# A change to a kernel

A Trainium2 kernel in Tile for eight cores. Each change is traced through the code before it is run; then its result is given, and at the end why.

## The reference

~~~python
import numpy as np
import jax
import jax.numpy as jnp
def _softmax(x, axis=-1):
    return jax.nn.softmax(x, axis=axis)
def _gelu(x):
    return jax.nn.gelu(x, approximate=True)
def _silu(x):
    return jax.nn.silu(x)
def _sigmoid(x):
    return jax.nn.sigmoid(x)
def _layernorm(x, axis=-1, eps=1e-05):
    m = jnp.mean(x, axis=axis, keepdims=True)
    v = jnp.var(x, axis=axis, keepdims=True)
    return (x - m) / jnp.sqrt(v + eps)
def _scatter_add(tgt, idx, src, axis=0):
    return tgt.at[idx].add(src)
def _segment_sum(src, seg, n):
    return jax.ops.segment_sum(src, seg, n)
kernel_name = 'mk_macaron_d1_jaxref_r8_f296b4'
def setup_float32(seed: int=0):
    np.random.seed(seed)
    _w = jnp.asarray
    def _L0_attn_setup():
        import jax, jax.numpy as jnp
        import numpy as np
        B, S, D = (4, 512, 128)
        H, HD = (16, 64)
        EPS = 1e-06
        def _feature_map(t):
            return jax.nn.elu(t) + 1.0
        key = jax.random.key(0)
        ks = jax.random.split(key, 9)
        sd = 1.0 / np.sqrt(D)
        x = jax.random.normal(ks[0], (B, S, D), dtype=jnp.float32)
        wq = jax.random.normal(ks[1], (D, H, HD), dtype=jnp.float32) * sd
        bq = jnp.zeros((H, HD), dtype=jnp.float32)
        wk = jax.random.normal(ks[2], (D, H, HD), dtype=jnp.float32) * sd
        bk = jnp.zeros((H, HD), dtype=jnp.float32)
        wv = jax.random.normal(ks[3], (D, H, HD), dtype=jnp.float32) * sd
        bv = jnp.zeros((H, HD), dtype=jnp.float32)
        wo = jax.random.normal(ks[4], (H, HD, D), dtype=jnp.float32) * (1.0 / np.sqrt(H * HD))
        bo = jnp.zeros((D,), dtype=jnp.float32)
        return {'x': x, 'wq': wq, 'bq': bq, 'wk': wk, 'bk': bk, 'wv': wv, 'bv': bv, 'wo': wo, 'bo': bo}
    _L0_attn_in = _L0_attn_setup()
    def _L0_ffn_setup():
        import jax, jax.numpy as jnp
        import numpy as np
        TOP_K = 2
        TEMP = 0.9
        EPS = 1e-05
        B, S, D, F, E = (2, 256, 128, 512, 8)
        def _moe_forward(x, gate_w, gate_b, w1, b1, w2, b2, ln_g, ln_b):
            logits = (x @ gate_w + gate_b) / TEMP
            topk_vals, topk_idx = jax.lax.top_k(logits, TOP_K)
            keep = jax.nn.one_hot(topk_idx, E, dtype=jnp.bool_).any(-2)
            masked = jnp.where(keep, logits, -jnp.inf)
            gate_probs = jax.nn.softmax(masked, axis=-1)
            h = jnp.einsum('bsd,edf->bsef', x, w1) + b1
            h = jax.nn.gelu(h, approximate=False)
            expert_out = jnp.einsum('bsef,efd->bsed', h, w2) + b2
            out = jnp.einsum('bse,bsed->bsd', gate_probs, expert_out)
            mu = out.mean(-1, keepdims=True)
            var = out.var(-1, keepdims=True)
            out = (out - mu) / jnp.sqrt(var + EPS) * ln_g + ln_b
            return out
        key = jax.random.key(0)
        ks = jax.random.split(key, 4)
        scale_in = 1.0 / np.sqrt(D)
        scale_ff = 1.0 / np.sqrt(F)
        return {'x': jax.random.normal(ks[0], (B, S, D), jnp.float32), 'gate_w': jax.random.normal(ks[1], (D, E), jnp.float32) * scale_in, 'gate_b': jnp.zeros((E,), jnp.float32), 'w1': jax.random.normal(ks[2], (E, D, F), jnp.float32) * scale_in, 'b1': jnp.zeros((E, F), jnp.float32), 'w2': jax.random.normal(ks[3], (E, F, D), jnp.float32) * scale_ff, 'b2': jnp.zeros((E, D), jnp.float32), 'ln_g': jnp.ones((D,), jnp.float32), 'ln_b': jnp.zeros((D,), jnp.float32)}
    _L0_ffn_in = _L0_ffn_setup()
    _d = {'L0_attn_x': _L0_attn_in['x'], 'L0_attn_wq': _L0_attn_in['wq'], 'L0_attn_bq': _L0_attn_in['bq'], 'L0_attn_wk': _L0_attn_in['wk'], 'L0_attn_bk': _L0_attn_in['bk'], 'L0_attn_wv': _L0_attn_in['wv'], 'L0_attn_bv': _L0_attn_in['bv'], 'L0_attn_wo': _L0_attn_in['wo'], 'L0_attn_bo': _L0_attn_in['bo'], 'L0_ffn_gate_w': _L0_ffn_in['gate_w'], 'L0_ffn_gate_b': _L0_ffn_in['gate_b'], 'L0_ffn_w1': _L0_ffn_in['w1'], 'L0_ffn_b1': _L0_ffn_in['b1'], 'L0_ffn_w2': _L0_ffn_in['w2'], 'L0_ffn_b2': _L0_ffn_in['b2'], 'L0_ffn_ln_g': _L0_ffn_in['ln_g'], 'L0_ffn_ln_b': _L0_ffn_in['ln_b']}
    _x0 = _d['L0_attn_x']
    _d['L0_attn_x'] = jax.random.normal(jax.random.fold_in(jax.random.key(0), 1), (4, 512, 128), dtype=_x0.dtype)
    del _x0
    return _d
def reference_float32(L0_attn_x, L0_attn_wq, L0_attn_bq, L0_attn_wk, L0_attn_bk, L0_attn_wv, L0_attn_bv, L0_attn_wo, L0_attn_bo, L0_ffn_gate_w, L0_ffn_gate_b, L0_ffn_w1, L0_ffn_b1, L0_ffn_w2, L0_ffn_b2, L0_ffn_ln_g, L0_ffn_ln_b):
    def _L0_attn_ref(x, wq, bq, wk, bk, wv, bv, wo, bo):
        import jax, jax.numpy as jnp
        import numpy as np
        B, S, D = (4, 512, 128)
        H, HD = (16, 64)
        EPS = 1e-06
        def _feature_map(t):
            return jax.nn.elu(t) + 1.0
        q = jnp.einsum('nsf,fhd->nshd', x, wq) + bq
        k = jnp.einsum('nsf,fhd->nshd', x, wk) + bk
        v = jnp.einsum('nsf,fhd->nshd', x, wv) + bv
        qm = _feature_map(q)
        km = _feature_map(k)
        kv = jnp.einsum('nshd,nshm->nhmd', km, v)
        z = 1.0 / (jnp.einsum('nlhd,nhd->nlh', qm, jnp.sum(km, axis=1)) + EPS)
        y = jnp.einsum('nlhd,nhmd,nlh->nlhm', qm, kv, z)
        out = jnp.einsum('nlhm,hmf->nlf', y, wo) + bo
        return out
    def _L0_ffn_ref(x, gate_w, gate_b, w1, b1, w2, b2, ln_g, ln_b):
        import jax, jax.numpy as jnp
        import numpy as np
        TOP_K = 2
        TEMP = 0.9
        EPS = 1e-05
        B, S, D, F, E = (2, 256, 128, 512, 8)
        def _moe_forward(x, gate_w, gate_b, w1, b1, w2, b2, ln_g, ln_b):
            logits = (x @ gate_w + gate_b) / TEMP
            topk_vals, topk_idx = jax.lax.top_k(logits, TOP_K)
            keep = jax.nn.one_hot(topk_idx, E, dtype=jnp.bool_).any(-2)
            masked = jnp.where(keep, logits, -jnp.inf)
            gate_probs = jax.nn.softmax(masked, axis=-1)
            h = jnp.einsum('bsd,edf->bsef', x, w1) + b1
            h = jax.nn.gelu(h, approximate=False)
            expert_out = jnp.einsum('bsef,efd->bsed', h, w2) + b2
            out = jnp.einsum('bse,bsed->bsd', gate_probs, expert_out)
            mu = out.mean(-1, keepdims=True)
            var = out.var(-1, keepdims=True)
            out = (out - mu) / jnp.sqrt(var + EPS) * ln_g + ln_b
            return out
        return _moe_forward(x, gate_w, gate_b, w1, b1, w2, b2, ln_g, ln_b)
    x = L0_attn_x
    x = x + 0.5 * _L0_ffn_ref(_layernorm(x, axis=-1), L0_ffn_gate_w, L0_ffn_gate_b, L0_ffn_w1, L0_ffn_b1, L0_ffn_w2, L0_ffn_b2, L0_ffn_ln_g, L0_ffn_ln_b)
    x = x + _L0_attn_ref(_layernorm(x, axis=-1), L0_attn_wq, L0_attn_bq, L0_attn_wk, L0_attn_bk, L0_attn_wv, L0_attn_bv, L0_attn_wo, L0_attn_bo)
    x = x + 0.5 * _L0_ffn_ref(_layernorm(x, axis=-1), L0_ffn_gate_w, L0_ffn_gate_b, L0_ffn_w1, L0_ffn_b1, L0_ffn_w2, L0_ffn_b2, L0_ffn_ln_g, L0_ffn_ln_b)
    return x
_drawn_inputs = setup_float32
def setup_float32(seed=0):
    import zlib
    import numpy as np
    out = dict(_drawn_inputs(seed))
    spreads = {'L0_attn_bq': (0.0, 0.8),
     'L0_attn_bk': (0.0, 0.8),
     'L0_attn_bv': (0.0, 0.1),
     'L0_attn_bo': (0.0, 0.1),
     'L0_ffn_gate_b': (0.0, 0.1),
     'L0_ffn_b1': (0.0, 0.1),
     'L0_ffn_b2': (0.0, 0.1),
     'L0_ffn_ln_g': (1.0, 0.2),
     'L0_ffn_ln_b': (0.0, 0.1)}
    factors = {'L0_attn_wq': 2.949, 'L0_attn_wk': 2.846}
    for name, (base, spread) in spreads.items():
        noise = np.random.default_rng([zlib.crc32(name.encode()), seed]).standard_normal(out[name].shape)
        drawn = base * np.exp(spread * noise) if base else spread * noise
        out[name] = jnp.asarray(drawn.astype(out[name].dtype))
    for name, factor in factors.items():
        out[name] = (out[name] * factor).astype(out[name].dtype)
    return out
def setup_inputs():
    return {k: jnp.asarray(v).astype(jnp.bfloat16) for k, v in setup_float32(0).items()}
def reference(**inputs):
    out = reference_float32(**{k: v.astype(jnp.float32) for k, v in inputs.items()})
    return jax.tree.map(lambda v: v.astype(jnp.bfloat16), out)
~~~

## The kernel

This version passes the check below.

~~~python
import concourse.bass as bass
from concourse import mybir
from concourse.libnrt import get_dma_mask_from_physical, logical_to_physical_core_id
AF = mybir.ActivationFunctionType
OP = mybir.AluOpType
BF = mybir.dt.bfloat16
F32 = mybir.dt.float32
ET = mybir.EngineType
EPS_LN = 1e-5
EPS_Z = 1e-6
TEMP = 0.9
NE = 8
def input_shard_spec():
    return {"L0_attn_x": ("core_a", ("core_b", "hbm"), None), "L0_attn_wo": (("core_b", "hbm"), None, None)}
def _route(arm, rank):
    lg = arm.logical
    node = arm.node_id_4
    me = logical_to_physical_core_id(lg, node, trn_type="TRN2")
    dst = logical_to_physical_core_id(lg - lg % 8 + rank, node, trn_type="TRN2")
    mask = get_dma_mask_from_physical(me, dst)
    return dict(pid=dst % 8, routing_id=arm.pa.rid, dma_engine_mask=mask), bin(mask).count("1")
def kernel(tc, ins, outs):
    nc = tc.nc
    V, S, G, T = nc.vector, nc.scalar, nc.gpsimd, nc.tensor
    out = outs[0]
    ins = {k: v[tuple(slice(None) for _ in v.shape)] for k, v in ins.items()}
    nosync = mybir.DependencyInfo(mybir.DependencyClass.NoSync, mybir.DependencyReason.DATA)
    def behind(i, after):
        tc.add_manual_dep(i.ins, after.ins.name, nosync, reason="issue order")
    with (
        tc.sbuf_pool(name="const", bufs=1) as cp,
        tc.sbuf_pool(name="work", bufs=4) as wp,
        tc.sbuf_pool(name="small", bufs=6) as sp,
        tc.psum_pool(name="big", bufs=4) as pbig,
        tc.psum_pool(name="py", bufs=2) as py,
        tc.psum_pool(name="pf", bufs=1) as pf,
        tc.psum_pool(name="pm", bufs=1) as pm,
    ):
        def row_bc(ap, n, p=128):
            return ap.rearrange("(o d) -> o d", o=1).to_broadcast([p, n])
        def ctile(shape, dt, name):
            return cp.tile(shape, dt, name=name)
        x0 = ctile([128, 2, 128], BF, "x0")
        w1s = ctile([128, NE, 512], BF, "w1s")
        w1 = ctile([128, NE, 512], BF, "w1")
        w2 = ctile([128, NE, 4, 128], BF, "w2")
        gwb = ctile([128, 8], BF, "gwb")
        gbt = ctile([128, 8], BF, "gbt")
        b2sb = ctile([8, 128], BF, "b2sb")
        lng_b = ctile([128, 128], BF, "lng_b")
        lnb_b = ctile([128, 128], BF, "lnb_b")
        bo_b = ctile([128, 128], BF, "bo_b")
        bq_r = ctile([64, 128], BF, "bq_r")
        mone = ctile([128, 1], F32, "mone")
        bkv = ctile([128, 512], BF, "bkv")
        wk = ctile([128, 1024], BF, "wk")
        wv = ctile([128, 1024], BF, "wv")
        wq = ctile([128, 1024], BF, "wq")
        wo = ctile([128, 2, 128], BF, "wo")
        wtile = ctile([128, 512], BF, "wtile")
        idf = ctile([128, 128], F32, "idf")
        idb = ctile([128, 128], BF, "idb")
        mt = ctile([128, 128], BF, "mt")
        mhalf = ctile([128, 1], F32, "mhalf")
        xn = ctile([128, 4, 128], F32, "xn")
        ones = ctile([128, 128], BF, "ones")
        dum = ctile([128, 1], F32, "dum")
        gw = ctile([128, 8], F32, "gw")
        gp = ctile([128, 128], F32, "gp")
        lnb_h = ctile([128, 128], F32, "lnb_h")
        ind = ctile([64, 4, 128], BF, "ind")
        selz = ctile([16, 8, 2, 64], BF, "selz")
        ksb = ctile([128, 2, 8, 16], BF, "ksb")
        kvp = ctile([128, 2, 4, 136], BF, "kvp")
        kvr = ctile([128, 2, 4, 136], BF, "kvr")
        w2s = ctile([128, 2, 2, 128], BF, "w2s")
        gath = ctile([128, 2, 4, 256], BF, "gath")
        x1 = ctile([128, 2, 128], F32, "x1")
        x2 = ctile([128, 2, 128], F32, "x2")
        x1b = ctile([128, 2, 128], F32, "x1b")
        xo = ctile([128, 2, 128], BF, "xo")
        xaT = ctile([128, 2, 128], BF, "xaT")
        km = ctile([128, 2, 1024], BF, "km")
        vv = ctile([128, 2, 1024], BF, "vv")
        qm = ctile([128, 2, 8, 128], BF, "qm")
        qz = ctile([128, 2, 8, 128], BF, "qz")
        W2 = ctile([128, 2, 8, 128], BF, "W2")
        P = nc.sync
        late = [G.memset(bkv[:], 1.0), G.memset(bq_r[:], 1.0)]
        def ld_w1(e):
            P.dma_start(out=w1s[:, e:e + 2], in_=ins["L0_ffn_w1"][e:e + 2].rearrange("e d f -> d e f"))
        def ld_w2(e):
            P.dma_start(out=w2[:, e:e + 2], in_=ins["L0_ffn_w2"][e:e + 2].rearrange("e (p j) d -> p e j d", j=4))
        for b in range(2):
            (P, G)[b].dma_start(out=x0[:, b], in_=ins["L0_attn_x"][b].rearrange("(q t) d -> t q d", t=2))
        ld_w1(0)
        P.dma_start(out=w1[127:128], in_=ins["L0_ffn_b1"].rearrange("(o e) f -> o e f", o=1))
        ld_w1(2)
        ld_w2(0)
        ld_w1(4)
        ld_w2(2)
        ld_w1(6)
        ld_w2(4)
        P.dma_start(out=b2sb[:], in_=ins["L0_ffn_b2"])
        ld_w2(6)
        P.dma_start(out=lng_b[:], in_=row_bc(ins["L0_ffn_ln_g"], 128))
        P.dma_start(out=lnb_b[:], in_=row_bc(ins["L0_ffn_ln_b"], 128))
        P.dma_start(out=wk[:], in_=ins["L0_attn_wk"].rearrange("f h d -> f (h d)"))
        P.dma_start(out=bkv[0:33:32], in_=ins["L0_attn_bk"].rearrange("(a h) d -> a (h d)", a=2))
        P.dma_start(out=bkv[64:97:32], in_=ins["L0_attn_bv"].rearrange("(a h) d -> a (h d)", a=2))
        P.dma_start(out=wv[:], in_=ins["L0_attn_wv"].rearrange("f h d -> f (h d)"))
        P.dma_start(out=bo_b[:], in_=row_bc(ins["L0_attn_bo"], 128))
        P.dma_start(out=wq[:], in_=ins["L0_attn_wq"].rearrange("f h d -> f (h d)"))
        bq_f = ins["L0_attn_bq"].rearrange("(c t) d -> c (t d)", t=2)
        P.dma_start(out=bq_r[0:4, :], in_=bq_f[0:4])
        P.dma_start(out=bq_r[32:36, :], in_=bq_f[4:8])
        P.dma_start(out=wo[:], in_=ins["L0_attn_wo"].rearrange("(c t) m f -> (t m) c f", t=2))
        class Blk:
            pass
        last_pow = [None]
        def rstd(mv):
            ve = sp.tile([128, 1], F32, name="ve")
            V.tensor_scalar(ve[:], mv[:, 1:2], EPS_LN, None, op0=OP.add)
            r = sp.tile([128, 1], F32, name="rstd")
            last_pow[0] = G.tensor_tensor(r[:], ve[:], mhalf[:], op=OP.pow)
            return r
        def stats(xap):
            st = sp.tile([128, 6], F32, name="st")
            V.bn_stats(st[:], xap)
            mv = sp.tile([128, 2], F32, name="mv")
            V.bn_aggr(mv[:], st[:])
            return mv, rstd(mv)
        def prep(e, act):
            ps = pbig.tile([128, 512], F32, name="big")
            T.matmul(ps[:], mt[:], w1s[:, e, :], start=True, stop=True)
            if act:
                S.copy(w1[0:127, e], ps[0:127])
            else:
                V.tensor_copy(w1[0:127, e], ps[0:127])
        def normed(*a):
            run(normed_steps(*a))
        def normed_steps(k, i, xb, mv, r):
            V.tensor_scalar(xn[:, i, 0:127], xb[:, 0:127], mv[:, 0:1], r[:], op0=OP.subtract, op1=OP.mult)
            yield
            k.tp = pm.tile([128, 128], F32, name="m")
            T.transpose(k.tp[:], xn[:, i], idf[:])
            k.xT = wp.tile([128, 128], BF, name="xT")
            V.tensor_copy(k.xT[:], k.tp[:])
            k.xTf = wp.tile([128, 128], F32, name="xTf")
            S.copy(k.xTf[:], k.tp[:])
            yield
        def gates(k, pool, name):
            lg = pool.tile([128, 8], F32, name=name)
            T.matmul(lg[:], k.xTf[:], gw[:], start=True, stop=True)
            yield
            mx = sp.tile([128, 8], F32, name="mx")
            V.max(mx[:], lg[:])
            nb = sp.tile([128, 1], F32, name="nb")
            V.tensor_scalar(nb[:], mx[:, 0:1], mx[:, 1:2], -0.5 / TEMP, op0=OP.add, op1=OP.mult)
            kh = sp.tile([128, 8], F32, name="kh")
            V.tensor_scalar(kh[:], lg[:], mx[:, 1:2], 0.5, op0=OP.is_ge, op1=OP.mult)
            th = sp.tile([128, 8], F32, name="th")
            S.activation(th[:], lg[:], AF.Tanh, scale=1.0 / TEMP, bias=nb[:])
            yield
            k.p = sp.tile([128, 8], F32, name="p")
            V.scalar_tensor_tensor(k.p[:], th[:], 1.0, kh[:], op0=OP.add, op1=OP.mult)
            k.acc = wp.tile([128, 128], F32, name="acc")
            yield
        def gates2(ka, kb):
            bc = lambda ap: ap.to_broadcast([128, 2, 8])
            lg = pm.tile([128, 2, 8], F32, name="m")
            for i, k in enumerate((ka, kb)):
                T.matmul(lg[:, i], k.xTf[:], gw[:], start=True, stop=True, skip_group_check=True)
            u = sp.tile([128, 2, 8], F32, name="u2")
            V.tensor_copy(u[:], lg[:])
            yield
            mx = sp.tile([128, 2, 8], F32, name="mx2")
            for i in range(2):
                V.max(mx[:, i], u[:, i])
            t2 = sp.tile([128, 2, 8], F32, name="t2")
            V.tensor_tensor(t2[:], u[:], bc(mx[:, :, 1:2]), op=OP.subtract)
            t1 = sp.tile([128, 2, 8], F32, name="t1")
            V.tensor_tensor(t1[:], u[:], bc(mx[:, :, 0:1]), op=OP.subtract)
            w = sp.tile([128, 2, 8], F32, name="w2")
            V.tensor_tensor(w[:], t1[:], t2[:], op=OP.add)
            th = sp.tile([128, 2, 8], F32, name="th2")
            S.activation(th[:], w[:], AF.Tanh, scale=0.5 / TEMP)
            kh = sp.tile([128, 2, 8], F32, name="kh2")
            V.tensor_scalar(kh[:], t2[:], 0.0, 0.5, op0=OP.is_ge, op1=OP.mult)
            yield
            p = sp.tile([128, 2, 8], F32, name="p2")
            V.scalar_tensor_tensor(p[:], th[:], 1.0, kh[:], op0=OP.add, op1=OP.mult)
            for i, k in enumerate((ka, kb)):
                k.p = p[:, i]
                k.acc = wp.tile([128, 128], F32, name="acc")
            yield
        def up(k, e):
            k.h = getattr(k, "h", {})
            hps = pbig.tile([128, 4, 128], F32, name="big")
            for j in range(4):
                T.matmul(hps[:, j], w1[:, e, :].rearrange("d (p j) -> d j p", j=4)[:, j, :], k.xT[:], start=True, stop=True, skip_group_check=True)
            k.h[e] = wp.tile([128, 4, 128], BF, name="hT")
            return S.activation(k.h[e][:], hps[:], AF.Gelu)
        def dmm(k, e, big=False):
            y = pbig.tile([128, 128], F32, name="big") if big else py.tile([128, 128], F32, name="y")
            for j in range(4):
                T.matmul(y[:], k.h[e][:, j], w2[:, e, j], start=(j == 0), stop=(j == 3))
            return y
        def dacc(k, e, first, y):
            if first:
                V.tensor_scalar(k.acc[:], y[:], k.p[:, e:e + 1], None, op0=OP.mult)
            else:
                V.scalar_tensor_tensor(k.acc[:], y[:], k.p[:, e:e + 1], k.acc[:], op0=OP.mult, op1=OP.add)
        def down(k, e, first, big=False):
            dacc(k, e, first, dmm(k, e, big))
        def pT(k, pool=pm, name="m", act=False):
            ptp = pool.tile([8, 128], F32, name=name)
            T.transpose(ptp[:], k.p[:], idf[:])
            k.pT = sp.tile([8, 128], BF, name="pT")
            (S.copy if act else V.tensor_copy)(k.pT[:], ptp[:])
        def bmm(k):
            yb = pf.tile([128, 128], F32, name="f")
            T.matmul(yb[:], k.pT[:], b2sb[:], start=True, stop=True)
            return yb
        def bias2(k):
            V.tensor_tensor(k.acc[:], bmm(k)[:], k.acc[:], op=OP.add)
        def finish(k, xres, dst):
            xb2 = wp.tile([128, 128], F32, name="xb2")
            G.tensor_tensor(xb2[:], xres, lnb_h[:], op=OP.add)
            st = sp.tile([128, 6], F32, name="st")
            V.bn_stats(st[:], k.acc[:])
            yield
            mv = sp.tile([128, 2], F32, name="mv")
            V.bn_aggr(mv[:], st[:])
            yield
            r = rstd(mv)
            t = wp.tile([128, 128], F32, name="t")
            V.scalar_tensor_tensor(t[:], k.acc[:], mv[:, 0:1], gp[:], op0=OP.subtract, op1=OP.mult)
            yield
            V.scalar_tensor_tensor(dst, t[:], r[:], xb2[:], op0=OP.mult, op1=OP.add)
            yield
        def finish_off(k, xres, dst):
            xb2 = wp.tile([128, 128], F32, name="xb2")
            G.tensor_tensor(xb2[:], xres, lnb_h[:], op=OP.add)
            st = sp.tile([128, 6], F32, name="st")
            V.bn_stats(st[:], k.acc[:])
            yield
            mv = sp.tile([128, 2], F32, name="mv")
            V.bn_aggr(mv[:], st[:])
            yield
            r = rstd(mv)
            yield
            nmr = sp.tile([128, 1], F32, name="nmr")
            V.tensor_scalar(nmr[:], mv[:, 0:1], r[:], -1.0, op0=OP.mult, op1=OP.mult)
            t = wp.tile([128, 128], F32, name="t")
            S.activation(t[:], k.acc[:], AF.Identity, scale=r[:], bias=nmr[:])
            G.tensor_tensor(t[:], t[:], gp[:], op=OP.mult)
            G.tensor_tensor(dst, t[:], xb2[:], op=OP.add)
            yield
        def ln2(b):
            st = sp.tile([128, 6], F32, name="st")
            V.bn_stats(st[:], x1[:, b])
            G.tensor_tensor(x1b[:, b], x1[:, b], bo_b[:], op=OP.add)
            yield
            mv = sp.tile([128, 2], F32, name="mv")
            V.bn_aggr(mv[:], st[:])
            yield
            r = rstd(mv)
            yield
            xnb = wp.tile([128, 128], BF, name="xnb")
            V.tensor_scalar(xnb[:], x1[:, b], mv[:, 0:1], r[:], op0=OP.subtract, op1=OP.mult)
            yield
            tp = pm.tile([128, 128], BF, name="m")
            T.transpose(tp[:], xnb[:], idb[:])
            yield
            V.tensor_copy(xaT[:, b], tp[:])
            yield
        def chain1(k, b):
            yield from finish(k, x0[:, b], x1[:, b])
            yield from ln2(b)
        def exps(ps):
            e = wp.tile([128, 512], BF, name="e")
            S.activation(e[:], ps, AF.Exp, bias=mone[:])
            return e
        def phi(dst, ps, e):
            V.scalar_tensor_tensor(dst, e[:], 1.0, ps, op0=OP.min, op1=OP.max)
        def kvbias(gs):
            pss = []
            for g in gs:
                ps = pbig.tile([128, 512], F32, name="big")
                pss.append(ps)
                n = 2 if g < 2 else 1
                T.matmul(ps[:], ones[32 * g:32 * g + n, :], bkv[32 * g:32 * g + n, :], start=True, stop=False, tile_position=(32 * g, 0), skip_group_check=True)
            return pss
        def kvmain(b, gs, pss):
            for ps, g in zip(pss, gs):
                h = slice((g % 2) * 512, (g % 2) * 512 + 512)
                T.matmul(ps[:], xaT[:, b], (wk, wv)[g // 2][:, h], start=False, stop=True, skip_group_check=True)
        def qhalf(b, h):
            ps = pbig.tile([128, 4, 128], F32, name="big")
            T.matmul(ps[:], bq_r[32 * h:32 * h + 5, :], ind[32 * h:32 * h + 5], start=True, stop=False, tile_position=(32 * h, 0), skip_group_check=True)
            for c in range(4 * h, 4 * h + 4):
                T.matmul(ps[:, c % 4], wq[:, c * 128:(c + 1) * 128], xaT[:, b], start=False, stop=True, skip_group_check=True)
            return ps[:].rearrange("p c t -> p (c t)")
        def qdst(b, h):
            return qm[:, b, 4 * h:4 * h + 4].rearrange("p c t -> p (c t)")
        def half(h):
            return slice(512 * h, 512 * h + 512)
        def kvacc(b):
            for h in range(2):
                kvps = pbig.tile([128, 4, 64], F32, name="big") if b else py.tile([128, 4, 64], F32, name="y")
                for c in range(4 * h, 4 * h + 4):
                    for t in range(2):
                        s = slice(c * 128 + 64 * t, c * 128 + 64 * t + 64)
                        T.matmul(kvps[64 * t:64 * t + 64, c % 4], vv[:, b, s], km[:, b, s], start=True, stop=True, tile_position=(0, 64 * t), skip_group_check=True)
                S.copy(kvp[:, b, 2 * h:2 * h + 2, 0:128], kvps[:].rearrange("p (q c) d -> p q (c d)", q=2))
                yield
            ksp = pm.tile([128, 8], F32, name="m")
            for c in range(8):
                T.matmul(ksp[:, c:c + 1], km[:, b, c * 128:(c + 1) * 128], ones[:, 0:1], start=True, stop=True, skip_group_check=True)
            V.tensor_copy(kvp[:, b, :, 128:136], ksp[:].unsqueeze(1).to_broadcast([128, 4, 8]))
            yield
        def kvsend(cc, b):
            for arm in tc.SwitchCoreId([ET.Pool], n=256):
                rank = arm.logical % 8
                tot = 0
                for d in (1, 2, 3, 0):
                    q = (rank + d) % 4
                    rt, n = _route(arm, rank // 4 * 4 + q)
                    tot += n
                    cc.remote_dma(kvr[:, b, rank % 4], kvp[:, b, q], remote_sem=cc.sems[b], **rt)
                cc.wait_inc(cc.sems[b], tot, acquire=[kvr[:, b]])
        def ksums(b):
            for t in range(2):
                r = slice(64 * t, 64 * t + 64)
                with nc.allow_low_precision("bf16 matmul operand"):
                    V.tensor_reduce(ksb[r, b].rearrange("p c h -> p (c h)")[:, t:127 + t:18], kvr[r, b, :, 128:136].rearrange("p s c -> p c s"), axis=mybir.AxisListType.X, op=OP.add)
        def w2mm(b):
            w2p = py.tile([128, 2, 128], F32, name="y")
            for c in range(2):
                for s in range(4):
                    for t in range(2):
                        r = slice(64 * t, 64 * t + 64)
                        T.matmul(w2p[r, c], kvr[r, b, s, 64 * c:64 * c + 64], wo[r, c], start=(s == 0), stop=(s == 3), tile_position=(64 * t, 64 * t), skip_group_check=True)
            S.copy(w2s[:, b], w2p[:])
        def w2send(cc, b):
            for arm in tc.SwitchCoreId([ET.Pool], n=256):
                rank = arm.logical % 8
                tot = 0
                for d in (1, 2, 3, 0):
                    rt, n = _route(arm, rank // 4 * 4 + (rank + d) % 4)
                    tot += n
                    cc.remote_dma(W2[:, b, 2 * (rank % 4):2 * (rank % 4) + 2], w2s[:, b], remote_sem=cc.sems[4 + b], **rt)
                cc.wait_inc(cc.sems[4 + b], tot, acquire=[W2[:, b]])
        def zfac(b):
            den = pf.tile([128, 16], F32, name="f")
            for c in range(8):
                T.matmul(den[:], qm[:, b, c], ksb[:, b, c], start=(c == 0), stop=(c == 7))
            yield
            de = sp.tile([128, 16], F32, name="de")
            V.tensor_scalar(de[:], den[:], EPS_Z, None, op0=OP.add)
            z = sp.tile([128, 16], F32, name="z")
            V.reciprocal(z[:], de[:])
            zp = pf.tile([16, 128], F32, name="f")
            T.transpose(zp[:], z[:], idf[:])
            yield
            zT = sp.tile([16, 128], BF, name="zT")
            V.tensor_copy(zT[:], zp[:])
            yield
            zrs = []
            for h in range(2):
                zr = py.tile([128, 4, 128], F32, name="y") if b == 0 else pf.tile([128, 4, 128], F32, name="f") if h == 0 else pm.tile([128, 4, 128], F32, name="m")
                for c in range(4 * h, 4 * h + 4):
                    T.matmul(zr[:, c % 4], selz[:, c].rearrange("p t d -> p (t d)"), zT[:], start=True, stop=True, skip_group_check=True)
                zrs.append(zr)
            yield
            for h in range(2):
                V.tensor_tensor(qz[:, b, 4 * h:4 * h + 4], qm[:, b, 4 * h:4 * h + 4], zrs[h][:], op=OP.mult)
                yield
        def attn_mm(b):
            at = py.tile([128, 128], F32, name="y")
            for c in range(8):
                T.matmul(at[:], qz[:, b, c], W2[:, b, c], start=(c == 0), stop=(c == 7))
            return at
        def attn_add(b, at):
            V.tensor_tensor(x2[:, b], at[:], x1b[:, b], op=OP.add)
        def run(g):
            for _ in g:
                pass
        def fill(n, pool=None):
            ps = pm.tile([128, 512], F32, name="m") if pool == "m" else pf.tile([128, 512], F32, name="f")
            for _ in range(n):
                T.matmul(ps[:], wtile[:, 0:128], wtile[:], start=True, stop=True, skip_group_check=True)
        def step(g, n=1):
            for _ in range(n):
                next(g, None)
        with tc.manual_schedule(engines={ET.DVE, ET.Activation, ET.PE}):
            V.memset(idf[:], 0.0)
            i0 = G.affine_select(out=idf[:], in_=idf[:], pattern=[[-1, 128]], compare_op=OP.not_equal, fill=1.0, base=0, channel_multiplier=1)
            V.memset(wtile[:], 0.0)
            V.memset(dum[:], 0.0)
            S.activation(dum[:], dum[:], AF.Gelu)
            V.memset(mhalf[:], -0.5)
            V.memset(xn[:, :, 127:128], 1.0)
            V.memset(ones[:], 1.0)
            V.memset(gbt[:], 0.0)
            V.memset(mone[:], -1.0)
            V.tensor_copy(idb[:], idf[:])
            i1 = G.affine_select(out=mt[:], in_=idb[:], pattern=[[0, 128]], compare_op=OP.not_equal, fill=-1.0, base=-127, channel_multiplier=1)
            G.memset(mt[:, 127:128], 0.0)
            behind(G.dma_start(out=gwb[:], in_=ins["L0_ffn_gate_w"]), i0)
            behind(G.dma_start(out=gbt[127:128], in_=ins["L0_ffn_gate_b"].rearrange("(o e) -> o e", o=1)), i0)
            V.memset(gath[:], 0.0)
            with tc.collective(replica_groups=[list(range(8))], shared_outs=[kvr[:], W2[:], gath[:]], sems=6) as cc:
                fill(6)
                kA, kB = Blk(), Blk()
                mA, rA = stats(x0[:, 0])
                mB, rB = stats(x0[:, 1])
                for m in late:
                    behind(m, last_pow[0])
                behind(G.memset(selz[:], 1.0), last_pow[0])
                G.affine_select(out=selz[:], in_=selz[:], pattern=[[-2, 8], [-1, 2], [0, 64]], compare_op=OP.is_equal, fill=0.0, base=0, channel_multiplier=1)
                behind(G.memset(ksb[:], 0.0), last_pow[0])
                behind(G.memset(ind[:], 1.0), last_pow[0])
                for g in (0, 32):
                    G.affine_select(out=ind[g:g + 4], in_=ind[g:g + 4], pattern=[[-1, 4], [0, 128]], compare_op=OP.is_equal, fill=0.0, base=0, channel_multiplier=1)
                prep(0, True)
                prep(1, True)
                normed(kA, 0, x0[:, 0], mA, rA)
                prep(2, True)
                fill(2)
                normed(kB, 1, x0[:, 1], mB, rB)
                prep(3, False)
                fill(2)
                gps = pm.tile([128, 8], F32, name="m")
                T.matmul(gps[:], mt[:], gwb[:], start=True, stop=False)
                T.matmul(gps[:], idb[96:128], gbt[96:128], start=False, stop=True, tile_position=(96, 0))
                V.tensor_copy(gw[:], gps[:])
                gAB = gates2(kA, kB)
                chA, chB = chain1(kA, 0), chain1(kB, 1)
                seq = [(kA, 0), (kA, 1), (kB, 0)] + [(kA, e) for e in range(2, 8)] + [(kB, e) for e in range(1, 8)]
                def ffn(seq, hooks):
                    done = set()
                    LA = 2
                    for i in range(len(seq) + LA):
                        if i < len(seq):
                            up(*seq[i])
                        for f in hooks.get(i, ()):
                            f()
                        if i >= LA:
                            k, e = seq[i - LA]
                            down(k, e, id(k) not in done)
                            done.add(id(k))
                def consts():
                    V.tensor_scalar(gp[:], lng_b[:], 0.5, None, op0=OP.mult)
                    V.tensor_scalar(lnb_h[:], lnb_b[:], 0.5, None, op0=OP.mult)
                hooks = {}
                def hook(i, *fs):
                    hooks.setdefault(i, []).extend(fs)
                hook(0, lambda: step(gAB))
                hook(1, lambda: step(gAB), lambda: prep(4, False))
                hook(2, lambda: step(gAB), lambda: prep(5, True))
                hook(3, lambda: prep(6, False))
                hook(4, lambda: prep(7, True))
                hook(6, lambda: consts())
                hook(7, lambda: pT(kA), lambda: pT(kB))
                hook(8, lambda: bias2(kA))
                hook(10, lambda: bias2(kB))
                hook(11, lambda: step(chA))
                hook(12, lambda: step(chA, 2))
                hook(14, lambda: step(chA, 2))
                hook(15, lambda: step(chA, 2))
                hook(17, lambda: step(chA))
                kvA = []
                hook(17, lambda: kvA.extend(kvbias((0, 1))))
                ffn(seq, hooks)
                kvA += kvbias((2, 3))
                fill(1)
                step(chA)
                step(chB)
                step(chA)
                kvmain(0, (0, 1, 2, 3), kvA)
                eka = [exps(kvA[h][:]) for h in range(2)]
                for h in range(2):
                    S.copy(vv[:, 0, half(h)], kvA[2 + h][:])
                step(chB, 3)
                phi(km[:, 0, half(0)], kvA[0][:], eka[0])
                step(chB)
                phi(km[:, 0, half(1)], kvA[1][:], eka[1])
                step(chB, 2)
                fill(3)
                qa = [qhalf(0, 0)]
                ac = kvacc(0)
                step(ac, 3)
                kvsend(cc, 0)
                qa.append(qhalf(0, 1))
                eqa = [exps(q) for q in qa]
                fill(1)
                step(chB, 2)
                kb = kvbias((0, 1))
                step(chB)
                kvmain(1, (0, 1), kb)
                ekb = [exps(kb[h][:]) for h in range(2)]
                phi(qdst(0, 0), qa[0], eqa[0])
                vb = kvbias((2,))
                kvmain(1, (2,), vb)
                S.copy(vv[:, 1, half(0)], vb[0][:])
                w2mm(0)
                w2send(cc, 0)
                ksums(0)
                phi(qdst(0, 1), qa[1], eqa[1])
                zA = zfac(0)
                step(zA)
                vb = kvbias((3,))
                kvmain(1, (3,), vb)
                S.copy(vv[:, 1, half(1)], vb[0][:])
                phi(km[:, 1, half(0)], kb[0][:], ekb[0])
                step(zA)
                fill(1, "m")
                step(zA)
                phi(km[:, 1, half(1)], kb[1][:], ekb[1])
                step(zA)
                qb = [qhalf(1, 0)]
                eqb = [exps(qb[0])]
                step(zA)
                ac = kvacc(1)
                step(ac, 2)
                step(zA)
                step(ac)
                kvsend(cc, 1)
                fill(1)
                attn_add(0, attn_mm(0))
                qb.append(qhalf(1, 1))
                eqb.append(exps(qb[1]))
                S.activation(dum[:], dum[:], AF.Gelu)
                fill(2)
                kA, kB = Blk(), Blk()
                st = sp.tile([128, 6], F32, name="st")
                V.bn_stats(st[:], x2[:, 0])
                mA = sp.tile([128, 2], F32, name="mv")
                V.bn_aggr(mA[:], st[:])
                rA = rstd(mA)
                w2mm(1)
                w2send(cc, 1)
                nA = normed_steps(kA, 2, x2[:, 0], mA, rA)
                phi(qdst(1, 0), qb[0], eqb[0])
                ksums(1)
                step(nA)
                phi(qdst(1, 1), qb[1], eqb[1])
                step(nA)
                zB = zfac(1)
                step(zB)
                gA, gB = gates(kA, pbig, "big"), gates(kB, pm, "m")
                fA, fB = finish_off(kA, x2[:, 0], xo[:, 0]), finish(kB, x2[:, 1], xo[:, 1])
                def store(b):
                    for arm in tc.SwitchCoreId([ET.Pool], n=256):
                        rank = arm.logical % 8
                        rt, n = _route(arm, 0)
                        g = 64 * (rank % 2)
                        for t in range(2):
                            cc.remote_dma(gath[g:g + 64, b, rank // 2, 128 * t:128 * t + 128], xo[64 * t:64 * t + 64, b], remote_sem=cc.sems[2 + b], **rt)
                        if b == 1 and rank == 0:
                            tot = 0
                            me = logical_to_physical_core_id(arm.logical, arm.node_id_4, trn_type="TRN2")
                            for s in range(8):
                                src = logical_to_physical_core_id(arm.logical + s, arm.node_id_4, trn_type="TRN2")
                                tot += 2 * bin(get_dma_mask_from_physical(src, me)).count("1")
                            for i in range(2):
                                cc.wait_inc(cc.sems[2 + i], tot, acquire=[gath[:, i]])
                up(kA, 0)
                step(zB)
                up(kA, 1)
                step(gA)
                step(zB, 2)
                step(gA)
                up(kA, 2)
                step(zB)
                y0 = dmm(kA, 0)
                up(kA, 3)
                step(gA)
                step(zB)
                up(kA, 4)
                dacc(kA, 0, True, y0)
                up(kA, 5)
                attn_add(1, attn_mm(1))
                st = sp.tile([128, 6], F32, name="st")
                V.bn_stats(st[:], x2[:, 1])
                pT(kA, pbig, "big")
                mB = sp.tile([128, 2], F32, name="mv")
                V.bn_aggr(mB[:], st[:])
                rB = rstd(mB)
                down(kA, 1, False)
                up(kA, 6)
                y2 = dmm(kA, 2)
                up(kA, 7)
                bias2(kA)
                y3 = dmm(kA, 3, True)
                y4 = dmm(kA, 4)
                nB = normed_steps(kB, 3, x2[:, 1], mB, rB)
                step(nB)
                dacc(kA, 2, False, y2)
                dacc(kA, 3, False, y3)
                step(nB)
                dacc(kA, 4, False, y4)
                down(kA, 5, False)
                y6 = dmm(kA, 6, True)
                up(kB, 0)
                step(gB)
                dacc(kA, 6, False, y6)
                step(gB)
                up(kB, 1)
                down(kA, 7, False)
                up(kB, 2)
                run(gB)
                y0 = dmm(kB, 0)
                up(kB, 3)
                step(fA)
                dacc(kB, 0, True, y0)
                pT(kB, act=True)
                step(fA)
                down(kB, 1, False)
                up(kB, 4)
                step(fA)
                down(kB, 2, False)
                up(kB, 5)
                down(kB, 3, False)
                bias2(kB)
                step(fA)
                store(0)
                up(kB, 6)
                down(kB, 4, False)
                up(kB, 7)
                down(kB, 5, False)
                down(kB, 6, False, True)
                down(kB, 7, False, True)
                run(fB)
                store(1)
        o = out.rearrange("b (j p t) d -> b p j (t d)", j=2, t=2)
        for b in range(2):
            for a in range(2):
                (nc.sync, nc.scalar)[a].dma_start(out=o[2 * a + b], in_=gath[:, b, 2 * a:2 * a + 2])
~~~

## The check

Each version is built for the chip and then run in the instruction-level simulator with its race detector on. The run must end, and the outputs must be finite and agree with the reference within bounds. A version can fail by a data race, a semaphore race, a deadlock, NaN or inf, wrong values, a read of memory that it has not written, or a refusal by the build. The simulator fills memory that was never written with NaN and refuses most reads of bytes that still belong to an earlier tile. Tile gives a tile its slot at its first write; tiles of one tag take their slots in the order in which the code first writes them, while other ready work may be reordered; a deadlock over slots is found when the kernel is built.

## Change 1, to the kernel above

~~~diff
--- before.py
+++ after.py
@@ -74,7 +74,7 @@
         kvp = ctile([128, 2, 4, 136], BF, "kvp")
         kvr = ctile([128, 2, 4, 136], BF, "kvr")
         w2s = ctile([128, 2, 2, 128], BF, "w2s")
-        gath = ctile([128, 2, 4, 256], BF, "gath")
+        gath = nc.dram_tensor("gath", [2, 8, 128, 128], BF)[:, :, :, :]
         x1 = ctile([128, 2, 128], F32, "x1")
         x2 = ctile([128, 2, 128], F32, "x2")
         x1b = ctile([128, 2, 128], F32, "x1b")
@@ -85,14 +85,13 @@
         qm = ctile([128, 2, 8, 128], BF, "qm")
         qz = ctile([128, 2, 8, 128], BF, "qz")
         W2 = ctile([128, 2, 8, 128], BF, "W2")
+        late = [G.memset(bkv[:], 1.0), G.memset(bq_r[:], 1.0)]
         P = nc.sync
-        late = [G.memset(bkv[:], 1.0), G.memset(bq_r[:], 1.0)]
         def ld_w1(e):
             P.dma_start(out=w1s[:, e:e + 2], in_=ins["L0_ffn_w1"][e:e + 2].rearrange("e d f -> d e f"))
         def ld_w2(e):
             P.dma_start(out=w2[:, e:e + 2], in_=ins["L0_ffn_w2"][e:e + 2].rearrange("e (p j) d -> p e j d", j=4))
-        for b in range(2):
-            (P, G)[b].dma_start(out=x0[:, b], in_=ins["L0_attn_x"][b].rearrange("(q t) d -> t q d", t=2))
+        P.dma_start(out=x0[:], in_=ins["L0_attn_x"].rearrange("b p d -> p b d"))
         ld_w1(0)
         P.dma_start(out=w1[127:128], in_=ins["L0_ffn_b1"].rearrange("(o e) f -> o e f", o=1))
         ld_w1(2)
@@ -410,7 +409,6 @@
             G.memset(mt[:, 127:128], 0.0)
             behind(G.dma_start(out=gwb[:], in_=ins["L0_ffn_gate_w"]), i0)
             behind(G.dma_start(out=gbt[127:128], in_=ins["L0_ffn_gate_b"].rearrange("(o e) -> o e", o=1)), i0)
-            V.memset(gath[:], 0.0)
             with tc.collective(replica_groups=[list(range(8))], shared_outs=[kvr[:], W2[:], gath[:]], sems=6) as cc:
                 fill(6)
                 kA, kB = Blk(), Blk()
@@ -556,17 +554,15 @@
                     for arm in tc.SwitchCoreId([ET.Pool], n=256):
                         rank = arm.logical % 8
                         rt, n = _route(arm, 0)
-                        g = 64 * (rank % 2)
-                        for t in range(2):
-                            cc.remote_dma(gath[g:g + 64, b, rank // 2, 128 * t:128 * t + 128], xo[64 * t:64 * t + 64, b], remote_sem=cc.sems[2 + b], **rt)
+                        cc.remote_dma(gath[b, rank], xo[:, b], remote_sem=cc.sems[2 + b], **rt)
                         if b == 1 and rank == 0:
                             tot = 0
                             me = logical_to_physical_core_id(arm.logical, arm.node_id_4, trn_type="TRN2")
                             for s in range(8):
                                 src = logical_to_physical_core_id(arm.logical + s, arm.node_id_4, trn_type="TRN2")
-                                tot += 2 * bin(get_dma_mask_from_physical(src, me)).count("1")
+                                tot += bin(get_dma_mask_from_physical(src, me)).count("1")
                             for i in range(2):
-                                cc.wait_inc(cc.sems[2 + i], tot, acquire=[gath[:, i]])
+                                cc.wait_inc(cc.sems[2 + i], tot, acquire=[gath[i]])
                 up(kA, 0)
                 step(zB)
                 up(kA, 1)
@@ -635,7 +631,8 @@
                 down(kB, 7, False, True)
                 run(fB)
                 store(1)
-        o = out.rearrange("b (j p t) d -> b p j (t d)", j=2, t=2)
-        for b in range(2):
-            for a in range(2):
-                (nc.sync, nc.scalar)[a].dma_start(out=o[2 * a + b], in_=gath[:, b, 2 * a:2 * a + 2])
+        for arm in tc.SwitchCoreId([ET.SP, ET.Activation], n=256):
+            if arm.logical % 8 == 0:
+                for b in range(2):
+                    for a in range(2):
+                        (nc.sync, nc.scalar)[a].dma_start(out=out[2 * a + b].rearrange("(q p) d -> q p d", q=4), in_=gath[b, 4 * a:4 * a + 4])
~~~

### Trace

1. The diff, hunk by hunk.
 - `gath` changes from an SBUF tile of [128, 2, 4, 256] to `nc.dram_tensor("gath", [2, 8, 128, 128], BF)`, 512 KiB in HBM.
 - The `late` line moves above `P = nc.sync`.
 - Two x0 loads, on SP and Pool, become one on SP with `"b p d -> p b d"`.
 - `V.memset(gath[:], 0.0)` goes.
 - `store` sends one DMA `gath[b, rank] <- xo[:, b]` instead of two of 64 partitions. `tot` loses its factor 2, and the acquire becomes `gath[i]`. Semaphores 2 and 3 are touched.
 - The four output DMAs are placed under `tc.SwitchCoreId([ET.SP, ET.Activation], n=256)`, for rank 0 only, with new index patterns.

2. Is the `late` move visible? The two memsets write `bkv` and `bq_r`. The name `P` is not used by them, and the loads of `bkv[0:33:32]` and `bq_r[0:4, :]` still come later in the code. `behind(m, last_pow[0])` still finds the same two objects. The move alters nothing.

3. Token order in x0. The per-core shard of `L0_attn_x` is [2, 128, 128].
 - Old: partition 64t+q held token 2q+t. New: partition p holds token p.
 - Shapes: source `p b d` is [128, 2, 128], and x0 is [128, 2, 128] with the same dtype.
 - Does anything between depend on the old order? The layernorms, the gates and the FFN work per token. `kvacc` contracts over all 128 token partitions, and `ksp` sums over them with `ones[:, 0:1]`; both are invariant under a permutation. `qm`, `qz` and `attn_mm` keep the token on the column and then on the output partition, and the residual `x1b[:, b]` has the same order. The `t` in `kvacc`, `ksums` and `w2mm` splits head pairs, not tokens.
 Only the store therefore has to agree, and step 5 looks at it.

4. The x0 load's neighbours. On SP it is still first, ahead of `ld_w1(0)`. The Pool queue loses one DMA, which had no explicit dependency recorded by `behind`. Both `stats(x0[:, 0])` and `stats(x0[:, 1])` now depend on the one DMA, whose wait Tile generates. The destination starts with dim 0 as the partition, 128 of them, so no later dim steps partitions.

5. Output indices by hand, with xo partition p = token p of rank's shard.
 - Rank 0, b=0: `gath[0, 0]` [128, 128]. Output a=0, b=0: `out[0]` as `(q p) d` with q=4 gives [4, 128, 128], and `gath[0, 0:4]` is [4, 128, 128]. Row q=0 is tokens 0..127.
 - Rank 5, b=1: `gath[1, 5]`. Output a=1, b=1: `out[3]`, `gath[1, 4:8]`, q=1, tokens 128..255.
 - Rank 7, b=1: q=3, tokens 384..511 of `out[3]`.
 The passing code put rank 5's b=1 at `gath[64:128, 1, 2]`, j=0, p=64..127, hence batch 3, tokens 128..255. Both maps name the same place, so the values survive the relabelling.

6. Semaphore counts. In `store(b)` each of the 8 ranks issues one remote DMA on `cc.sems[2 + b]`. The waiter sums one `count("1")` per source for s = 0..7. With one DMA per source and one count per source, the total is right for sems 2 and 3 alike. The old factor 2 matched the two DMAs of the t loop, and both factors disappeared together. Is each semaphore used by anything else? `kvsend` uses 0 and 1, `w2send` uses 4 and 5, so 2 and 3 belong to `store` alone. Could the wait for one value be met early? It asks for the full sum, so every increment must have arrived. `rank == 0` makes `arm.logical + s` name the eight cores of the group.

7. Is every byte of `gath` that is read also written? On rank 0 the eight senders cover `gath[b, 0..7]` for b=0 and b=1, each a whole [128, 128] block: all 16 blocks. The removed memset supplied zeros on ranks 1..7, where the old code read `gath` unconditionally. The new read is behind `if arm.logical % 8 == 0`, so those ranks no longer read it. No unwritten read remains on any rank.

8. Are the reads ordered after the remote writes? `cc.wait_inc(cc.sems[2 + i], tot, acquire=[gath[i]])` runs on Pool in rank 0's arm, and names all of `gath[0]` and `gath[1]`. The output DMAs on SP and ACT read `gath[b, 4 * a:4 * a + 4]`, which lies inside the acquired ranges and comes after in the code. Tile derives a semaphore from Pool to SP and ACT if it tracks this tensor. The tensor is passed by access pattern in `shared_outs` and in `acquire`, the same way as the SBUF ones. Whether tracking of a raw DRAM tensor is as full as that of a pool tile is not printed; the acquire line at least states the dependency. The Trainium skill's DMA page says the full semaphore count is what means that the data has landed, and the wait asks for that.

9. Is a remote DMA into HBM legal? The skill's page on debugging hangs counts "a remote DMA into HBM" among remote writes, so such transfers exist. Source `xo[:, b]` has 128 partitions with 256-byte rows, and the destination block is contiguous with the same element count and dtype: no cast, no transpose. No crossbar transpose by DMA is in the kernel, so the cycle warned of there does not arise. How the address of `gath`, a DRAM tensor in `shared_outs`, is resolved on the remote core is in code that is not printed.

10. Write overlap. Different ranks write different `gath[b, rank]`, and store(0) and store(1) write different b. Nothing on rank 0 writes `gath` locally before or after, now that the memset is gone, so a WAW pair cannot form. xo is read by the DMA after `finish_off` wrote `xo[:, 0]` from Pool, and after `finish` wrote `xo[:, 1]` from DVE; the tile dependency covers both.

11. The other ranks' `out`. Ranks 1..7 now leave their copy of `out` unwritten, hence NaN if looked at. In the passing version those ranks wrote zeros to every block, which disagrees with the reference, and it passed. The compared output is therefore rank 0's. A finiteness test over all copies would be separate, and no line shows one. This remains open, though it leans towards harmless.

12. Build side of the last hunk. The switch names SP and Activation, and only `nc.sync` and `nc.scalar` issue inside it. It stands outside `manual_schedule` as before. `out[2 * a + b]` indexes the output by an integer, giving [512, 128], and q=4 divides 512. The DMA is DRAM to DRAM, plain, on HWDGE queues: legal. SBUF use falls by 4 KiB per partition.

13. Weighing. Indices, counts, coverage and ordering agree. The riskiest new access is the SP/ACT read of the DRAM `gath` on rank 0, closed by `cc.wait_inc(..., acquire=[gath[i]])` with `tot` equal to all eight senders' increments. What remains is unprinted handling: a DRAM tensor in `shared_outs` (a refusal, or a race), and the unwritten `out` on ranks 1..7 (NaN). Neither follows from a printed line. The forecast is a pass.

Verdict before the run: it passes the check (chance of passing: 77 in 100).

### Result

The version passed the check.

## Why change 1 passed

A near version produced NaN or inf:

~~~text
concourse.bass_interp.WorkerFailure: Worker process crashed during simulation: 2 (exit code 1), 3 (exit code 1), 4 (exit code 1), 5 (exit code 1), 6 (exit code 1), 7 (exit code 1), 8 (exit code 1)
Worker 2 raised bass_rust.NonfiniteError: gath has 65536 nan elements, 100%
(The other workers' errors are in this exception's `raised`, and on stderr.)
~~~

From that version to this one:

~~~diff
--- before.py
+++ after.py
@@ -632,5 +632,7 @@
                 run(fB)
                 store(1)
-        for b in range(2):
-            for a in range(2):
-                (nc.sync, nc.scalar)[a].dma_start(out=out[2 * a + b].rearrange("(q p) d -> q p d", q=4), in_=gath[b, 4 * a:4 * a + 4])
+        for arm in tc.SwitchCoreId([ET.SP, ET.Activation], n=256):
+            if arm.logical % 8 == 0:
+                for b in range(2):
+                    for a in range(2):
+                        (nc.sync, nc.scalar)[a].dma_start(out=out[2 * a + b].rearrange("(q p) d -> q p d", q=4), in_=gath[b, 4 * a:4 * a + 4])
~~~

The most fragile place is the final read of `gath`. It is now DRAM that nothing initialises, since `V.memset(gath[:], 0.0)` is gone, and every `store` sends its block through `_route(arm, 0)`, to rank 0 alone. On ranks 1 to 7 no write reaches their own `gath`.

The near version differs only in the output DMAs standing outside any switch, so each rank read its own copy. Its message fits: workers 2 to 8 crash and worker 1 is not listed; worker 2 reports `gath has 65536 nan elements, 100%`. 65536 is 4 x 128 x 128, one read of `gath[b, 4 * a:4 * a + 4]`. The line that prevents this is `if arm.logical % 8 == 0:`.

On rank 0 the reads are covered. Eight ranks write `gath[b, rank]` for both b, all 16 blocks. `cc.wait_inc(cc.sems[2 + i], tot, acquire=[gath[i]])` announces the sum of one mask count per source, matching one DMA per source. The call itself holds no engine; it makes later reads of the acquired buffer wait, the four output DMAs included.

Token order holds too: x0 partition p is token p, and `gath[b, rank]` returns it to row p of the rank's quarter.

On a chip. No chip run of this version is shown, and a pass in the simulator leaves that open.

The trace in hindsight. Step 7 decided it: the removed zeros served ranks 1 to 7, and the rank test keeps those ranks from reading.

Step 10 says "the tile dependency covers both"; the printed code does not contradict it. Step 11's doubt is settled: the unwritten `out` on ranks 1 to 7 does not fail the check. Step 8's doubt about tracking a raw DRAM tensor and step 9's about `shared_outs` in DRAM are settled for the simulator by the pass; both rested on lines not printed.

Recounted: 512 KiB for `gath`, 16 blocks, 4 KiB of SBUF per partition saved, rank 5 at batch 3 tokens 128 to 255. All hold. Step 8 is false in one point: it says that `cc.wait_inc` "runs on Pool in rank 0's arm" and that a semaphore then leads from Pool to SP and ACT. The call executes nothing and only declares the count. The output DMAs stand after the join and read the acquired buffer, so they themselves wait for the largest total that an arm announced, which is rank 0's `tot`. The step's conclusion, that the reads are ordered after the writes, stands.

To carry over. When a gather buffer filled on one core loses its initial memset, check that every core that reads it is a core that receives the writes, and that the announced count drops together with the number of sends.
